# A change to a kernel

A Trainium2 kernel in raw Bass. Each change is traced through the code before it is run; then its result is given, and at the end why.

## The inputs

From the reference program:

~~~python
kernel_name = 'mk_perceiver_d1_seqx_r2_0a805f'
~~~

The reference program's inputs, by name, type and shape:

~~~text
x: float32 [64, 32, 512]
ctx_768: float32 [64, 257, 384]
L0_xattn_w_q: float32 [512, 1024]
L0_xattn_w_k: float32 [384, 1024]
L0_xattn_w_v: float32 [384, 1024]
L0_xattn_w_o: float32 [1024, 512]
L0_xattn_b_o: float32 [512]
L0_attn_w_attn: float32 [512, 1536]
L0_attn_w_proj: float32 [512, 512]
L0_attn_decay_raw: float32 [16]
L0_ffn_w1: float32 [512, 2048]
L0_ffn_b1: float32 [2048]
L0_ffn_w2: float32 [2048, 512]
L0_ffn_b2: float32 [512]
~~~

## The kernel

This version passes the check below. Parts that the changes do not touch are left out, as marked.

~~~python
from contextlib import ExitStack
import concourse.bass as bass
from concourse import mybir
F32 = mybir.dt.float32
F32R = mybir.dt.float32r
F16 = mybir.dt.float16
BF16 = mybir.dt.bfloat16
ALU = mybir.AluOpType
ACT = mybir.ActivationFunctionType
AX = mybir.AxisListType.X
P = 128
BANK = 512
QUAD = 32
HI, LO = 0, 1
# ... lines 15 to 17 left out
B, T, C = 64, 32, 512
S, CC = 257, 384
# ... lines 20 to 22 left out
ROWS = B * T
INNER = HX * DX
DMA = 16
class Room:
# ... lines 27 to 32 left out
    def sb(self, name, shape, dt=F32, side=None):
        return self.stack.enter_context(self.nc.sbuf_tensor(f"{self.name}_{name}", shape, dt, side=side))
    def ring(self, name, n, shape, dt=F32):
        return [self.sb(f"{name}{i}", shape, dt) for i in range(n)]
    def banks(self, name, n):
        t = self.stack.enter_context(
            self.nc.psum_tensor(f"{self.name}_bank_{name}", [P, n, BANK], F32))
        return [t[:, i, :] for i in range(n)]
    def sems(self, *names):
        made = [self.nc.alloc_semaphore(name=f"{self.name}_{n}") for n in names]
        self.used += made
        return made
    def sem_ring(self, name, n):
        return self.sems(*[f"{name}{i}" for i in range(n)])
def f32(ap):
    return ap.bitcast(F32)
def three(a, b):
    return [(a(HI), b(HI)), (a(HI), b(LO)), (a(LO), b(HI))]
def accumulate(e, out, terms):
    last = len(terms) - 1
    for n, (lhsT, rhs) in enumerate(terms):
        made = e.matmul(out, lhsT, rhs, start=n == 0, stop=n == last)
# ... lines 55 to 60 left out
        pattern=[[-1, P]], channel_multiplier=1).then_inc(ready, 1)
class Scaled:
    def __init__(self, room, ident, ident_ready, banks, moments, z=(), parts=None, side=None):
        self.ident, self.ident_ready, self.banks, self.moments = ident, ident_ready, banks, moments
# ... lines 65 to 69 left out
        self.steps, self.rooted, self.chain, self.turned, self.hi, self.lo = room.sems(
            "ln_steps", "ln_rooted", "ln_chain", "ln_turned", "ln_hi", "ln_lo")
    def part(self, j):
# ... lines 73 to 75 left out
    def guard(self, e, j=0):
        at = self.part(j)
        e.tensor_scalar(self.safe[:, at], self.moments[:, at, 1], EPS, None, ALU.add).then_inc(self.steps, 1)
    def finish(self, e, j=0):
        at, n = self.part(j), 7 * j
# ... lines 81 to 98 left out
    def scale(self, e, i, x):
        for j, (first, _) in enumerate(self.parts):
# ... lines 101 to 106 left out
    def turn(self, e, i):
# ... lines 108 to 111 left out
        if i >= len(self.banks):
            e.wait_ge(self.lo, i - len(self.banks) + 1)
        for k in range(C // P):
            made = e.transpose(bank[:, k * P:(k + 1) * P], z[:, k * P:(k + 1) * P], self.ident[:])
        made.then_inc(self.turned, 1)
    def high(self, e, i, zt, row):
        bank = self.banks[i % len(self.banks)].rearrange("p (k r) -> p k r", k=C // P)
        e.wait_ge(self.turned, i + 1)
        e.activation(zt[:, HI, :, row:row + P], bank, ACT.Copy).then_inc(self.hi, 1)
    def low(self, e, i, zt, row):
        bank = self.banks[i % len(self.banks)].rearrange("p (k r) -> p k r", k=C // P)
        e.wait_ge(self.hi, i + 1)
        e.tensor_tensor(zt[:, LO, :, row:row + P], bank, f32(zt[:, HI, :, row:row + P]),
                        ALU.subtract).then_inc(self.lo, 1)
class FirstRows:
    def __init__(self, nc, stack, ident, ident_ready, moments):
        room = stack.enter_context(Room(nc, "p4a"))
# ... lines 129 to 137 left out
class FirstProducts:
    def __init__(self, nc, stack, ident, ident_ready, moments):
        room = stack.enter_context(Room(nc, "p5a"))
        self.early = 4
        self.w1 = room.sb("w1", [P, 2, C // P, C], F32R, side="right")
        self.zt = room.sb("zt", [P, 2, C // P, self.early * P], F32R, side="right")
        self.norm = Scaled(room, ident, ident_ready, [], moments, parts=[(0, self.early), (self.early, ROWS // P)],
                           side="right")
        self.w_in, self.w_hi, self.w_lo = room.sems("w_in", "w_hi", "w_lo")
def cross_attention(nc, stack, ident, ident_ready, x_rows, w_q, w_k, w_v, w_o, b_o, ctx_dram, q_dram, o_dram,
                    x1_dram, moments, w_attn, w_proj):
    G = 512
    NR, NQ, KT, NM = G // P, ROWS // G, C // P, INNER // P
    GB = 8
    GR = GB * T
# ... lines 153 to 158 stand in the diff
    KEYS = SP * P
    SCALE = DX ** -0.5
    KO, NX = INNER // P, GR // P
    EARLY = 6
    with Room(nc, "p2") as room:
        def carve(within, name, shape, dt=F32):
            return within.enter_context(nc.sbuf_tensor(f"p2_{name}", shape, dt))
        with ExitStack() as first:
            wq = carve(first, "wq", [P, 2, KT, INNER], F32R)
            zts = [carve(first, f"zt{i}", [P, 2, KT, G], F32R) for i in range(2)]
            xs = [carve(first, f"x{i}", [P, C])[:] for i in range(4)]
            raw = [carve(first, f"raw{i}", [P, INNER])[:] for i in range(3)]
            wkr = carve(first, "wk_raw", [P, KC, INNER])
        with ExitStack() as second:
            qo = carve(second, "qo", [P, 2, KC, GB, HX, T], F32R)
        wattn = carve(stack, "wattn", [P, 2, KT, 3 * C], F32R)
        wproj = carve(stack, "wproj", [P, 2, KT, C], F32R)
        ahead = FirstRows(nc, stack, ident, ident_ready, moments)
        third = room.stack
        x1s = [carve(third, f"x1_{i}", [P, C]) for i in range(3)]
        carve(third, "gap", [P, 432])
        with ExitStack() as second:
            wk = carve(second, "wk", [P, 2, NM, CC], F32R)
        wo_early = carve(third, "wo_early", [P, 2, EARLY, C], F32R)
        with ExitStack() as second:
            quad = carve(second, "quad", [P, 2, 2, GR], F32R)
# ... lines 185 to 191 stand in the diff
        o_early, os_early = carve(third, "o_in0", [P, KO, GR]), carve(third, "o0", [P, 2, KO, GR], F32R)
        o_late, bias = carve(third, "o_in1", [P, KO, GR]), carve(third, "bias", [P, C])
        carve(third, "rest", [P, 384])
        with ExitStack() as second:
            wv = carve(second, "wv", [P, KC, HX, 2, DX], F32R)
        os_late = carve(third, "o1", [P, 2, KO, GR], F32R)
        carve(third, "rest_of_wv", [P, 2048])
        o_in, os_ = [o_early, o_late], [os_early, os_late]
        odd = room.sb("odd", [P, KC, B])
        probs_all = room.sb("probs", [P, 6 * S])
        probs = [probs_all[:, i * S:(i + 1) * S] for i in range(6)]
# ... lines 203 to 210 stand in the diff
        small = room.ring("small", 4, [P, 4])
        x_stats = room.ring("x_stats", 2, [P, 6])
        x_moments = room.sb("x_moments", [P, ROWS // P, 2])
        q_hi, q_lo = ([ctx[i][:].rearrange("p s k c -> p (s k c)")[:, j * G:(j + 1) * G] for j in range(3)]
                      for i in range(2))
        z = [probs_all[:, i * C:(i + 1) * C] for i in range(3)]
        b_score, b_mix = room.banks("score", 3), room.banks("mix", KC)
        b_probt, b_turn = (room.banks(n, 1)[0] for n in ("probt", "turn"))
        NS = len(b_score)
        NE = NS + 2 + KC
        TURN, PROBT, MIX = NS, NS + 1, NS + 2
        def edge_bank(g, j):
            at = j % NE
# ... lines 224 to 226 left out
        b_out = [*b_mix, b_score[2]]
        b_x1 = [edge_bank(NG, j) for j in range(3)]
        b_wk = [b_probt, b_turn]
        ready, = room.sems("exp_ready")
        norm = Scaled(room, ident, ident_ready, b_score[0:2], x_moments, z=z,
                      parts=[(g * NR, (g + 1) * NR) for g in range(NQ)])
        ahead.norm.banks = [b_turn]
        x_in, raw_in, q_out = (room.sem_ring(n, k) for n, k in (("x_in", 4), ("raw_in", 3), ("q_out", 3)))
        x_seen, wk_in, wq_hi, wq_pool, wq_dve, wv_hi, wv_lo = room.sems(
            "x_seen", "wk_in", "wq_hi", "wq_pool", "wq_dve", "wv_hi", "wv_lo")
        wk_turned, wk_hi, wk_lo = room.sems("wk_turned", "wk_hi", "wk_lo")
# ... lines 238 to 243 stand in the diff
            "scored", "topped", "exped", "inverted", "normal")
        probs_turned, probt_hi, probt_lo, mixed, out_hi, out_lo = room.sems(
            "probs_turned", "probt_hi", "probt_lo", "mixed", "out_hi", "out_lo")
        queried, qo_hi, qo_lo, qo_mid, qo_pool, valued, o_half, o_whole = room.sems(
# ... lines 248 to 250 left out
        bias_in, w_hi, w_lo, os_hi, os_lo, os_pool, put, biased, added, x1_seen = room.sems(
            "bias_in", "w_hi", "w_lo", "os_hi", "os_lo", "os_pool", "put", "biased", "added", "x1_seen")
        boundary, steps = [], []
        for g in range(NG + 1):
# ... lines 255 to 277 left out
        def after_boundary(e, g, bank):
            bank_is_free(e, [u for j, u in enumerate(boundary[g]) if j % NE == bank][-1])
        def before_boundary(e, g, j):
            if j >= NE:
                bank_is_free(e, boundary[g][j - NE])
            elif j < NS and g == 0:
                e.wait_ge(norm.lo, NQ * NR)
                e.wait_ge(lowered, NQ * NM)
# ... lines 286 to 292 stand in the diff
                e.wait_ge(probt_lo, 2 * g * GB)
            elif g == 0:
                e.wait_ge(lowered, NQ * NM - 4 + j - MIX + 1)
            else:
                e.wait_ge(out_lo, KC * (g * GB - 1) + j - MIX + 1)
# ... lines 298 to 301 left out
        blocks = [([head_rows(k // 2 * 4 + k % 2 + i) for i in (0, 2)], wo(k)) for k in range(KO)]
# ... lines 303 to 317 left out
        def outs_are_split(e, g):
            if g == 0:
                e.wait_ge(os_pool, KO // 4)
            e.wait_ge(os_lo, KO // 2 * (g + 1) - KO // 4)
        def load_block(e, k):
            if k == 0:
                e.wait_ge(queried, UNITS * NT * NG)
            if last_user(k) is not None:
                e.wait_ge(w_lo, last_user(k) + 1)
            rows = P // len(blocks[k][0])
            for i, source in enumerate(blocks[k][0]):
                e.dma_start(w_raw[buffer(k)][i * rows:(i + 1) * rows, :], source).then_inc(w_in[buffer(k)], DMA)
        def high_block(e, k):
            e.wait_ge(w_in[buffer(k)], DMA * pieces(k))
            e.activation(blocks[k][1][:, HI], w_raw[buffer(k)][:], ACT.Copy).then_inc(w_hi, 1)
# ... lines 333 to 336 left out
        def load_out(e, g):
            if g >= 2:
                outs_are_split(e, g - 2)
            if g == NG - 1:
                for i in range(2):
                    e.wait_ge(o_gone[i], DMA * NG * NT // 2)
            e.dma_start(o_in[g % 2][:], o_dram[:, g * GR:(g + 1) * GR].rearrange(
                "(k p) r -> p k r", p=P)).then_inc(o_got[g % 2], DMA)
        def high_out(e, g, i):
# ... lines 346 to 350 left out
            e.activation(os_[g % 2][:, HI, two, :], o_in[g % 2][:, two, :], ACT.Copy).then_inc(os_hi, 1)
        def low_out(e, g, i, done):
            e.wait_ge(os_hi, KO // 2 * g + i + 1)
            two = slice(2 * i, 2 * i + 2)
            e.tensor_tensor(os_[g % 2][:, LO, two, :], o_in[g % 2][:, two, :], f32(os_[g % 2][:, HI, two, :]),
                            ALU.subtract).then_inc(done, 1)
# ... lines 357 to 367 left out
        def sync(e):
# ... lines 369 to 376 left out
            def store_query(n, g, m):
                rows, cols = slice(m * P, (m + 1) * P), slice(g * G, (g + 1) * G)
                e.wait_ge(copied, n + 1)
# ... lines 380 to 389 stand in the diff
                    e.wait_ge(shifted, b)
                e.dma_start(odd_in[:], ctx_dram[b, KEYS:S, :].to_broadcast([P, CC])).then_inc(odd_got, DMA)
            def load_queries(g, t):
                tile, cols = quads[t % NQB], slice(g * GR, (g + 1) * GR)
                if t == 0:
                    for i in range(3):
                        e.wait_ge(q_out[i], 2 * DMA * len(range(i, (g * GR // G + 1) * NM, 3)))
                    if g > 0:
                        e.wait_ge(queried, UNITS * NT * g)
                elif t == NQB:
                    e.wait_ge(queried, UNITS * (g * NT + 1))
                elif g > 0:
                    e.wait_ge(mixed, KC * (g * GB - 1))
# ... lines 403 to 405 left out
            def store_values(g, t):
                e.wait_ge(o_whole, 2 * (g * NT + t + 1))
                e.dma_start(o_dram[2 * t * P:2 * (t + 1) * P, g * GR:(g + 1) * GR].rearrange(
                    "(s p) r -> p s r", p=P), o_out[t % 2]).then_inc(o_gone[t % 2], DMA)
            for i in range(NR):
# ... lines 411 to 420 stand in the diff
                    for k in range(KC):
                        weights_are_split(e, k + 3 if k + 3 < KT else k)
                        e.dma_start(raw[k], w_v[k * P:(k + 1) * P, :]).then_inc(raw_in[k], DMA)
# ... lines 424 to 428 left out
                if g == 1:
                    for t in range(NQB):
                        load_queries(0, t)
# ... lines 432 to 437 stand in the diff
                        store_values(g - 1, t)
                    elif t == 0:
                        load_queries(g, NQB)
# ... lines 441 to 446 stand in the diff
                        load_queries(g + 1, 1)
                        load_queries(g + 1, 2)
                    if g == NG - 1 and b % GB < EARLY:
                        load_block(e, b % GB)
                if g == NG - 1:
                    e.wait_ge(mixed, KC * B)
                    load_out(e, 0)
                    for k in range(EARLY, KO):
                        load_block(e, k)
            def load_rows(n):
                if n >= 3:
                    e.wait_ge(x1_gone[n % 3], DMA * (n // 3))
                    e.wait_ge(x1_seen, 2 * (n - 2))
                e.dma_start(x1s[n % 3][:], x_rows[n * P:(n + 1) * P, :]).then_inc(x1_got[n % 3], DMA)
            e.wait_ge(valued, 2 * NT * NG)
            load_out(e, 1)
            load_rows(0)
            e.dma_start(bias[:], b_o[None, :].to_broadcast([P, C])).then_inc(bias_in, DMA)
            load_rows(1)
            for g in range(NG):
                for k in later(g):
                    load_block(e, k)
                if g + 2 < NG:
                    load_out(e, g + 2)
                for n in range(g * NX, (g + 1) * NX):
                    e.wait_ge(added, n + 1)
                    e.dma_start(x1_dram[n * P:(n + 1) * P, :], x1s[n % 3][:]).then_inc(x1_gone[n % 3], DMA)
                    if n + 2 < NG * NX:
# ... lines 475 to 481 left out
            for i in range(3):
                e.wait_ge(x1_gone[i], DMA * len(range(i, NG * NX, 3)))
        def gpsimd(e):
# ... lines 485 to 487 left out
            def low_query_weights(k):
                e.wait_ge(wq_hi, k + 1)
                e.tensor_tensor(wq[:, LO, k, :], raw[k % 3], f32(wq[:, HI, k, :]), ALU.subtract).then_inc(wq_pool, 1)
            def split_query(g, t):
                n = g * NT + t
                hi, lo = (qo[:, s, 1, :, 4 * t:4 * t + 3:2, :].rearrange("p b h t -> p h b t") for s in (HI, LO))
                whole = plain[t % 2].rearrange("p (h b t) -> p h b t", h=2, b=GB)
                e.wait_ge(qo_hi, n * UNITS + ASIDE + 1)
                e.tensor_copy(hi, whole).then_inc(qo_mid, 1)
                e.wait_ge(qo_mid, n + 1)
                e.tensor_tensor(lo, whole, f32(hi), ALU.subtract).then_inc(qo_pool, 1)
            def low_value_weights(k):
                e.wait_ge(wv_hi, k + 1)
                e.tensor_tensor(wv[:, k, :, LO, :], raw[k].rearrange("p (h d) -> p h d", d=DX),
                                f32(wv[:, k, :, HI, :]), ALU.subtract).then_inc(wv_lo, 1)
# ... lines 503 to 511 left out
            def scale(b, tile):
# ... lines 513 to 542 left out
            for n in range(NG * NX):
                e.wait_ge(x1_got[n % 3], DMA * (n // 3 + 1))
                e.tensor_tensor(x1s[n % 3][:], x1s[n % 3][:], bias[:], ALU.add).then_inc(biased, 1)
# ... lines 546 to 549 left out
        def tensor(e):
# ... lines 551 to 557 left out
            def project_first():
                for k in range(KT):
                    weights_are_split(e, k)
                    for m in range(4):
                        for n, (a, b) in enumerate(((HI, HI), (HI, LO), (LO, HI))):
                            made = e.matmul(b_out[m], wq[:, a, k, m * P:(m + 1) * P], zts[0][:, b, k, :],
                                            start=k == 0 and n == 0, stop=k == KT - 1 and n == 2)
                        if k == KT - 1:
# ... lines 566 to 572 stand in the diff
                    made = e.transpose(b_wk[pair % 2][:, k * P:(k + 1) * P],
                                       wkr[:, k, pair * P:(pair + 1) * P], ident[:])
                made.then_inc(wk_turned, 1)
# ... lines 576 to 606 stand in the diff
                if gb == 0 and tile < NS:
# ... lines 608 to 619 stand in the diff
                else:
                    e.wait_ge(probt_lo, 2 * b + half)
                for i in range(2):
                    n = b * NT + 2 * half + i
                    e.wait_ge(normal, n + 1)
                    for s in range(SP):
                        at = s * 2 * P + i * P
                        made = e.transpose(b_probt[:, at:at + P], probs[n % 6][:, s * P:(s + 1) * P],
                                           ident[:])
                made.then_inc(probs_turned, 1)
            def mix(b, m):
# ... lines 631 to 636 left out
                else:
                    e.wait_ge(out_lo, KC * (b - 1) + m + 1)
# ... lines 639 to 641 left out
            def add_values(g, t, i, side, ks, bank):
                h, cols = 4 * t + 2 * i + side, slice(side * GR, (side + 1) * GR)
                for k in ks:
                    if h == 0:
                        e.wait_ge(out_lo, KC * (g * GB + GB - 1) + k + 1)
# ... lines 647 to 654 left out
            def project_values(g, t, j):
# ... lines 656 to 664 left out
                for u, (tile, i, bank) in enumerate(two):
# ... lines 666 to 668 left out
                    add_values(g, tile, i, 1, range(KC), bank).then_inc(valued, 1)
            def project_queries(g, t, j):
# ... lines 671 to 673 left out
                for m in range(KC):
# ... lines 675 to 678 left out
                    for i in range(2):
                        part = slice(i * GR, (i + 1) * GR)
                        for n, (a, b) in enumerate(((HI, HI), (HI, LO), (LO, HI))):
                            first = e.matmul(even[:, part], wk[top, a, 2 * t + i, cols], tile[top, b, i, :],
                                             start=n == 0, stop=n == 2)
                            second = e.matmul(odds[:, part], wk[low, a, 2 * t + i, cols], tile[low, b, i, :],
                                              start=n == 0, stop=n == 2)
                    first.then_inc(queried, 1)
                    second.then_inc(queried, 1)
            for i in range(NR):
                norm.turn(e, i)
            e.wait_ge(norm.lo, NR)
            project_first()
            for g in range(NQ):
                if g > 0:
                    e.wait_ge(norm.lo, NR * (g + 1))
                for m in range(4 if g == 0 else 0, NM):
                    project(g, m)
                    for i in turned_at(g, m):
                        norm.turn(e, i)
                    if g == 1:
# ... lines 700 to 707 stand in the diff
                        project_values(g - 1, t, j)
                    else:
                        project_queries(g, t, j)
# ... lines 711 to 727 stand in the diff
                    if not first:
                        mix(b - 1, 1)
                    if last:
                        turn_probs(b, 1)
                    if not first:
                        mix(b - 1, 2)
                    if last:
                        for m in range(KC):
                            mix(b, m)
            e.wait_ge(w_lo, KO)
            for g in range(NG):
                outs_are_split(e, g)
                for n in range(g * NX, (g + 1) * NX):
# ... lines 741 to 744 left out
                    rows = slice((n % NX) * P, (n % NX + 1) * P)
# ... lines 746 to 748 left out
                    if n in turned_at_tile:
                        if turned_at_tile[n] == 0:
                            after_boundary(e, NG, TURN)
                        ahead.norm.turn(e, turned_at_tile[n])
        def scalar(e):
            def high_query_weights(k):
                e.wait_ge(raw_in[k % 3], DMA * (k // 3 + 1))
                e.activation(wq[:, HI, k, :], raw[k % 3], ACT.Copy).then_inc(wq_hi, 1)
            def high_value_weights(k):
                e.wait_ge(raw_in[k], DMA * (len(range(k, KT, 3)) + 1))
# ... lines 759 to 771 stand in the diff
                if b == 0:
                    for i in range(3):
                        e.wait_ge(q_out[i], 2 * DMA * len(range(i, NQ * NM, 3)))
                e.wait_ge(shifted, b + 1)
                e.activation(ctx[b % 2][:, HI], ctx_in[b % 2][:], ACT.Copy).then_inc(ctx_hi, 1)
            def exponent(b, tile):
# ... lines 778 to 780 left out
                if tile == 0 and b > 0 and b % GB == 0:
                    e.wait_ge(o_gone[1], DMA * NT // 2 * (b // GB))
# ... lines 783 to 787 left out
            def high_probs(b, half):
                if half == 0 and b >= 2:
                    e.wait_ge(mixed, KC * (b - 1))
# ... lines 791 to 793 left out
                e.activation(probt[b % 2][:, HI, :, half * 2 * P:(half + 1) * 2 * P],
                             b_probt.rearrange("p (s r) -> p s r", s=SP), ACT.Copy).then_inc(probt_hi, 1)
            def high_mix(b, m):
                e.wait_ge(mixed, KC * b + m + 1)
                e.activation(qo[:, HI, m, b % GB, :, :].rearrange("p h t -> p (h t)"), b_mix[m],
                             ACT.Identity, bias=odd[:, m, b:b + 1]).then_inc(out_hi, 1)
            def half_value(g, t, j):
                n = g * NT + t
                if n >= 2:
                    e.wait_ge(o_gone[t % 2], DMA * (n // 2))
                for i, (low, high) in enumerate(((0, DX), (DX, 0))):
                    e.wait_ge(valued, 2 * n + i + 1)
                    e.activation(o_out[t % 2][low:low + DX, :, :].rearrange("p h r -> p (h r)"),
                                 edge_bank(g + 1, j + i)[high:high + DX, :], ACT.Copy).then_inc(o_half, 1)
            def high_query(g, t, j):
                if g > 0:
                    e.wait_ge(valued, ((g - 1) * NT + t + 1) * 2)
                for u in range(UNITS):
# ... lines 812 to 814 left out
                    if on_pool(n):
                        if g * NT + t >= 2:
                            e.wait_ge(qo_pool, g * NT + t - 1)
                        e.activation(plain[t % 2], bank, ACT.Copy).then_inc(qo_hi, 1)
                    else:
                        e.activation(
                            qo[:, HI, m, :, 4 * t + side:4 * t + side + 3:2, :].rearrange(
                                "p b h t -> p h b t"),
                            bank.rearrange("p (h b t) -> p h b t", h=2, b=GB), ACT.Copy).then_inc(qo_hi, 1)
# ... lines 824 to 829 left out
            for g in range(NQ):
                for m in range(NM):
# ... lines 832 to 835 left out
                    e.activation(q_hi[n % 3], b_out[n % 4], ACT.Copy).then_inc(copied, 1)
# ... lines 837 to 840 left out
                    if g == 0 and 1 <= m <= KC:
                        high_value_weights(m - 1)
                    if g == 1:
                        e.wait_ge(wk_turned, m + 1)
                        e.activation(wk[:, HI, m, :], b_wk[m % 2][:, 0:CC], ACT.Copy, scale=SCALE).then_inc(wk_hi, 1)
                    if g == 2 and m == 1:
# ... lines 847 to 852 stand in the diff
            e.activation(small[0][:, 3:4], f32(none[:, 0:1]), ACT.Exp).then_inc(ready, 1)
            for g in range(NG + 1):
                for kind, t, j in steps[g]:
# ... lines 856 to 859 left out
                    if g == NG and t == 1:
                        for k in range(EARLY, KO):
                            high_block(e, k)
                        for i in range(KO // 2):
# ... lines 864 to 866 left out
                for b in range(g * GB, (g + 1) * GB):
                    first, last, more = b == g * GB, b == (g + 1) * GB - 1, b + 1 < B
# ... lines 869 to 904 left out
        def vector(e):
            def stats(i):
                e.wait_ge(x_in[i % 4], DMA * (i // 4 + 1))
                e.bn_stats(x_stats[i % 2][:], xs[i % 4]).then_inc(x_seen, 1)
                e.wait_ge(x_seen, 2 * i + 1)
                e.bn_aggr(x_moments[:, i, :], x_stats[i % 2][:]).then_inc(x_seen, 1)
# ... lines 911 to 922 stand in the diff
                    e.wait_ge(normal, n - 3)
                e.wait_ge(scored, n + 1)
                e.tensor_reduce(small[n % 4][:, 0:1], b_score[n % NS][:, 0:S], AX, ALU.max,
# ... lines 926 to 930 left out
            def low_probs(b, half):
                e.wait_ge(probt_hi, 2 * b + half + 1)
                hi, lo = (probt[b % 2][:, s, :, half * 2 * P:(half + 1) * 2 * P] for s in (HI, LO))
                e.tensor_tensor(lo, b_probt.rearrange("p (s r) -> p s r", s=SP), f32(hi),
                                ALU.subtract).then_inc(probt_lo, 1)
            def low_mix(b, m):
                e.wait_ge(out_hi, KC * b + m + 1)
                hi, lo = (qo[:, s, m, b % GB, :, :].rearrange("p h t -> p (h t)") for s in (HI, LO))
                e.scalar_tensor_tensor(out=lo, in0=b_mix[m], scalar=odd[:, m, b:b + 1], in1=f32(hi),
                                       op0=ALU.add, op1=ALU.subtract).then_inc(out_lo, 1)
            def whole_value(g, t, j):
                for i, low in enumerate((0, DX)):
# ... lines 943 to 945 left out
                    e.tensor_tensor(both, edge_bank(g + 1, j + i)[mine, :], both, ALU.add).then_inc(o_whole, 1)
            def low_query(g, t, j):
                for u in range(UNITS):
# ... lines 949 to 952 left out
                    hi, lo = (qo[:, s, m, :, 4 * t + side:4 * t + side + 3:2, :].rearrange(
                        "p b h t -> p h b t") for s in (HI, LO))
                    e.tensor_tensor(
                        lo, edge_bank(g, j + u).rearrange("p (h b t) -> p h b t", h=2, b=GB),
                        f32(hi), ALU.subtract).then_inc(qo_lo, 1)
# ... lines 958 to 966 left out
            for g in range(NQ):
                for m in range(NM):
# ... lines 969 to 976 left out
                    e.tensor_tensor(q_lo[n % 3], b_out[n % 4], f32(q_hi[n % 3]), ALU.subtract).then_inc(lowered, 1)
# ... lines 978 to 980 left out
                        norm.low(e, i, zts[(g + 1) % 2], i % NR * P)
                    if g == 1:
                        e.wait_ge(wk_hi, m + 1)
# ... lines 984 to 991 stand in the diff
                        whole_value(g - 1, t, j)
                    else:
                        low_query(g, t, j)
                    if g == NG and t == 1:
                        for k in range(EARLY, KO):
                            low_block(e, k)
                        for i in range(KO // 4):
                            low_out(e, 0, i, os_lo)
                if g == NG:
# ... lines 1001 to 1006 stand in the diff
                        low_probs(b - 1, 1)
                    top(b, 1)
                    if more:
# ... lines 1010 to 1015 stand in the diff
                    if more:
                        low_turned(b + 1, 1)
                    if not first:
                        low_mix(b - 1, 0)
                    low_probs(b, 0)
                    if not first:
# ... lines 1022 to 1027 stand in the diff
                        for m in range(KC):
                            low_mix(b, m)
                    if g == NG - 1 and 1 <= b % GB <= EARLY:
                        low_block(e, b % GB - 1)
            for g in range(NG):
                if g + 1 < NG:
                    for i in range(KO // 2):
                        low_out(e, g + 1, i, os_lo)
                for n in range(g * NX, (g + 1) * NX):
                    e.wait_ge(put, n + 1)
                    e.wait_ge(biased, n + 1)
                    e.tensor_tensor(x1s[n % 3][:], b_x1[n % 3], x1s[n % 3][:], ALU.add).then_inc(added, 1)
# ... lines 1040 to 1059 left out
def self_attention(nc, ahead, after, x1_dram, wattn, wproj, decay_raw, w_1, x2_dram, x2_moments, ended):
    G = ahead.group
    NR, NT, KT = G // P, ROWS // P, C // P
    NB = P // T
    HG = P // DS
    NM = HS // HG
    SCALE = 1.0 / float(DS) ** 0.5
    parts = [slice(j * QUAD, (j + 1) * QUAD) for j in range(NB)]
    with Room(nc, "p4") as room:
# ... lines 1069 to 1086 left out
        after.norm.z = norm.z
        mm = room.banks("mm", 3)
        blocks = room.stack.enter_context(nc.psum_tensor("p4_bank_blocks", [P, NB, NM, HG, T], F32))
        y_in, y_out = (room.sem_ring(n, 3) for n in ("y_in", "y_out"))
        counted, decay_in, made, logged = room.sems("counted", "decay_in", "mask_made", "mask_logged")
        queried, q_hi, q_lo, keyed, k_hi, k_lo = room.sems("queried", "q_hi", "q_lo", "keyed", "k_hi", "k_lo")
        valued, v_hi, v_lo = room.sems("valued", "v_hi", "v_lo")
        scored, masked, topped, less, exped, summed, inverted, normal, flipped = room.sems(
# ... lines 1095 to 1110 left out
        def bank_is_free(e, kind, n):
            at = use_at[kind, n]
# ... lines 1113 to 1190 left out
        def tensor(e):
# ... lines 1192 to 1201 left out
            def project_values(n):
                rows = slice(n % NR * P, (n % NR + 1) * P)
# ... lines 1204 to 1207 left out
            def scores(t):
                g, rows = t // NR, slice(t % NR * P, (t % NR + 1) * P)
# ... lines 1210 to 1339 left out
        def vector(e):
            def low_slice(kind, s, tiles, seen, done):
                half = slice(2 * (s % 2), 2 * (s % 2) + 2)
                hi, lo = (tiles[s // 2 % 2][:, h, half, :].rearrange("p m r -> p (m r)") for h in (HI, LO))
# ... lines 1344 to 1432 left out
def feed_forward(nc, ahead, x2_dram, w_1, b_1, w_2, b_2, out_rows):
    G = 512
    NR, NG = G // P, ROWS // G
# ... lines 1436 to 1442 left out
    NT = NG * KF
    PAIR = QUAD + 1
    with Room(nc, "p5") as room:
# ... lines 1446 to 1451 left out
        minus, last, base, quarter, scratch = (
# ... lines 1453 to 1476 left out
        blocks = []
# ... lines 1478 to 1503 left out
        def x_is_in(e, kind, i):
            at = x_at[kind, i]
            e.wait_ge(x_in[at % len(xs)], DMA * (at // len(xs) + 1))
        norm.banks, norm.place = room.banks("turn", 1), lambda i: x_of("z", i)
        def sync(e):
# ... lines 1509 to 1530 left out
            at = 0
# ... lines 1532 to 1618 left out
        def scalar(e):
# ... lines 1620 to 1630 left out
            for n in range(NT + 1):
# ... lines 1632 to 1649 left out
                if n >= 1:
# ... lines 1651 to 1653 left out
                    e.activation(ht[(n - 1) % 2][:, HI, :], m_[(n - 1) % SETS][:], ACT.Identity,
                                 bias=minus[:]).then_inc(h_hi, 1)
# ... lines 1656 to 1723 left out
def build(nc, x, ctx_768, L0_xattn_w_q, L0_xattn_w_k, L0_xattn_w_v, L0_xattn_w_o, L0_xattn_b_o,
# ... lines 1725 to 1732 left out
    with ExitStack() as kept:
        x1_moments, x2_moments = (kept.enter_context(nc.sbuf_tensor(
            n, [P, ROWS // P, 2], F32)) for n in ("x1_moments", "x2_moments"))
        ident = kept.enter_context(nc.sbuf_tensor("ident", [P, P], F32))
# ... lines 1737 to 1749 left out
def kernel(**inputs):
# ... lines 1751 to 1756 left out
    for name in _INS:
        a = _np.ascontiguousarray(inputs[name])
        arrays[f"in_{name}_dram"] = a
        args.append(nc.dram_tensor(f"in_{name}_dram", a.shape, _mybir.dt.from_np(a.dtype), kind="ExternalInput").ap())
    for i, (shape, dtype) in enumerate(_OUTS):
        dt = _mybir.dt.from_np(_np.dtype(dtype))
        args.append(nc.dram_tensor(f"out_{i}_dram", shape, dt, kind="ExternalOutput").ap())
    build(nc, *args)
    r = _run(nc, [arrays], core_ids=[0])
    got = tuple(r.results[0][f"out_{i}_dram"] for i in range(len(_OUTS)))
    return got[0]
~~~

## The check

Each version is built for the chip and then run in the instruction-level simulator with its race detector on. The run must end, and the outputs must be finite and agree with the reference within bounds. A version can fail by a data race, a semaphore race, a deadlock, NaN or inf, wrong values, a read of memory that it has not written, or a refusal by the build. The simulator fills memory that was never written with NaN and refuses most reads of bytes that still belong to an earlier tile. The race detector takes semaphore waits and drains, with what follows from them, as order. Queue order serves between TensorE's matmuls and transposes, except in the row-tile case below; on another engine it does not order a compute instruction's write after an earlier compute instruction's read, whatever the distance. It also counts as data races, when nothing orders them, two engines on one PSUM bank and 32-partition quadrant, reads included; two matmuls from different row tiles of one tiling mode into one bank and quadrant; and two Pool instructions in which different Q7 cores both read or both write the same 16 partitions, the cores being counted from each operand's start partition. A wait on an engine's compute instruction covers its earlier compute instructions. Most reads of SBUF or PSUM bytes last written under another tensor's name are refused, padding included.

## Change 1, to the kernel above

~~~diff
--- before.py
+++ after.py
@@ -153,6 +153,7 @@
     KC = CC // P
     SP = S // P
     HT = P // T
+    NQD = P // QUAD
     NT = HX // HT
     NG = B // GB
     ROW = NT * P
@@ -185,7 +186,10 @@
             ctx_in = [carve(second, f"ctx_in{i}", [P, SP, CC]) for i in range(2)]
             odd_in = carve(second, "odd_in", [P, CC])
             ctx = [carve(second, f"ctx{i}", [P, 2, SP, CC], F32R) for i in range(2)]
-            ctxt = carve(second, "ctxt", [P, 2, 2, KC, KEYS], F32R)
+            ctxt = [carve(second, "ctxt0", [P, 2, KC, KEYS], F32R)]
+            with ExitStack() as boundaries:
+                o_first = carve(boundaries, "o_out", [P, 2, GR])
+            ctxt.append(carve(second, "ctxt1", [P, 2, KC, KEYS], F32R))
             probt = [carve(second, f"probt{i}", [P, 2, SP, ROW], F32R) for i in range(2)]
         w_raw = [carve(third, f"w_raw{i}", [P, C]) for i in range(4)]
         wo_late = carve(third, "wo_late", [P, 2, KO - EARLY, C], F32R)
@@ -203,8 +207,10 @@
         quads = [quad[:], *(probt[0][:].rearrange("p s k r -> p (s k r)")[:, i * 4 * GR:(i + 1) * 4 * GR].rearrange(
             "p (s u r) -> p s u r", s=2, u=2) for i in range(2))]
         NQB = len(quads)
-        none = room.sb("none", [P, P], F32R)
-        o_out = [room.sb("o_out", [P, 2, GR])[:], probs_all[:, 4 * S:4 * S + 2 * GR].rearrange(
+        none = room.sb("none", [P, 2], F32R)
+        blocks_in = room.sb("blocks_in", [P, SP * NQD, KC, QUAD])
+        odd_minus = room.sb("odd_minus", [P, KC, B])
+        o_out = [o_first[:], probs_all[:, 4 * S:4 * S + 2 * GR].rearrange(
             "p (h r) -> p h r", h=2)]
         plain = [probs_all[:, i * 2 * GR:(i + 1) * 2 * GR] for i in range(2)]
         x1_stats = room.ring("x1_stats", 2, [P, 6])
@@ -238,6 +244,7 @@
         projected, copied, lowered = room.sems("projected", "copied", "lowered")
         none_set, odds_got, odds_turned, odds_out = room.sems("none_set", "odds_got", "odds_turned", "odds_out")
         ctx_got, q_got, o_gone = (room.sem_ring(n, k) for n, k in (("ctx_got", 2), ("q_got", NQB), ("o_gone", 2)))
+        blocks_got, = room.sems("blocks_got")
         odd_got, shifted, turned, ctxt_hi, ctxt_lo, ctx_hi, ctx_lo = room.sems(
             "odd_got", "shifted", "turned", "ctxt_hi", "ctxt_lo", "ctx_hi", "ctx_lo")
         scored, topped, exped, inverted, normal = room.sems(
@@ -286,7 +293,7 @@
             elif j < NS:
                 e.wait_ge(exped, NT * g * GB)
             elif j == TURN:
-                e.wait_ge(ctxt_lo, 2 * min(g * GB + 1, B))
+                e.wait_ge(ctxt_lo, KC * min(g * GB + 1, B))
             elif j == PROBT and g == 0:
                 e.wait_ge(wk_lo, NM)
             elif j == PROBT:
@@ -380,10 +387,16 @@
                 e.dma_start(q_dram[HI, rows, cols], f32(q_hi[n % 3])).then_inc(q_out[n % 3], DMA)
                 e.wait_ge(lowered, n + 1)
                 e.dma_start(q_dram[LO, rows, cols], f32(q_lo[n % 3])).then_inc(q_out[n % 3], DMA)
+            def load_blocks(b):
+                if b >= 1:
+                    e.wait_ge(turned, KC * b)
+                for q in range(NQD):
+                    e.dma_start(blocks_in[q * QUAD:(q + 1) * QUAD, :, :, :].rearrange("p i j c -> p i (j c)"),
+                                ctx_dram[b, 0:KEYS, q * KC * QUAD:(q + 1) * KC * QUAD].rearrange(
+                                    "(i p) n -> p i n", p=QUAD)).then_inc(blocks_got, DMA)
             def load_context(b):
                 if b >= 2:
                     e.wait_ge(ctx_lo, b - 1)
-                    e.wait_ge(turned, 2 * (b - 1))
                 e.dma_start(ctx_in[b % 2][:], ctx_dram[b, 0:KEYS, :].rearrange(
                     "(s p) c -> p s c", p=P)).then_inc(ctx_got[b % 2], DMA)
                 if b >= 1:
@@ -411,10 +424,13 @@
                 load_x(i)
             for k in range(KT):
                 load_query_weights(k)
-            e.dma_start(wkr[:], w_k.rearrange("(k p) n -> p k n", p=P)).then_inc(wk_in, DMA)
+            for q in range(NQD):
+                e.dma_start(wkr[q * QUAD:(q + 1) * QUAD], w_k[q * KC * QUAD:(q + 1) * KC * QUAD, :].rearrange(
+                    "(j c) n -> c j n", c=QUAD)).then_inc(wk_in, DMA)
             for i in range(NR, 2 * NR):
                 load_x(i)
             e.dma_start(ctx_in[1][0:B, 0, :], ctx_dram[:, KEYS, :]).then_inc(odds_got, DMA)
+            load_blocks(0)
             load_context(0)
             for g in range(NQ):
                 if g == 0:
@@ -432,6 +448,7 @@
                 if g == 2:
                     e.wait_ge(odds_turned, 1)
                     load_context(1)
+            load_blocks(1)
             for g in range(NG + 1):
                 for kind, t, _ in steps[g]:
                     if kind == "o":
@@ -441,6 +458,7 @@
                 for b in range(g * GB, (g + 1) * GB if g < NG else 0):
                     if b + 2 < B:
                         load_context(b + 2)
+                        load_blocks(b + 2)
                     if b % GB == GB - 2 and g + 1 < NG:
                         load_queries(g + 1, 0)
                     if b % GB == GB - 1 and g + 1 < NG:
@@ -566,7 +584,7 @@
                             made.then_inc(projected, 1)
             def turn_weights(pair):
                 if pair == 0:
-                    e.wait_ge(wk_in, DMA)
+                    e.wait_ge(wk_in, NQD * DMA)
                 if pair >= 2:
                     e.wait_ge(wk_lo, pair - 1)
                 for k in range(KC):
@@ -576,31 +594,17 @@
             def turn_odds():
                 e.wait_ge(odds_got, DMA)
                 e.wait_ge(wk_lo, NM)
+                rows = ctx_in[1][0:B, 0, :]
+                by_block = rows.rearrange("b (q j c) -> b j q c", j=KC, c=QUAD)
                 for k in range(KC):
-                    made = e.transpose(b_turn[:, k * B:(k + 1) * B], ctx_in[1][0:B, 0, k * P:(k + 1) * P],
-                                       ident[0:B, 0:B])
+                    e.transpose(b_turn[:, k * B:(k + 1) * B], rows[:, k * P:(k + 1) * P], ident[0:B, 0:B])
+                    made = e.transpose(b_turn[:, (KC + k) * B:(KC + k + 1) * B], by_block[:, k], ident[0:B, 0:B])
                 made.then_inc(odds_turned, 1)
-            def turn_context(b, part):
-                blocks = (0, 1) if part == 0 else (2,)
-                if part == 0:
-                    e.wait_ge(shifted, b + 1)
-                if part == 0 and b % GB == 1:
-                    after_boundary(e, b // GB, TURN)
-                elif b == 0 and part == 0:
-                    e.wait_ge(odds_out, 1)
-                elif 2 * b + part > 0:
-                    e.wait_ge(ctxt_lo, 2 * b + part)
-                for k in blocks:
-                    for s in range(SP):
-                        at = (k % 2) * KEYS + s * P
-                        made = e.transpose(b_turn[:, at:at + P], ctx_in[b % 2][:, s, k * P:(k + 1) * P],
-                                           ident[:])
-                made.then_inc(turned, 1)
             def scores(b, tile):
                 g, n, gb = b // GB, b * NT + tile, b % GB
                 heads = slice(tile * HT, (tile + 1) * HT)
                 if tile == 0:
-                    e.wait_ge(ctxt_lo, 2 * (b + 1))
+                    e.wait_ge(ctxt_lo, KC * (b + 1))
                 if gb == 0:
                     e.wait_ge(qo_lo, low_count((g * NT + tile + 1) * UNITS - 1))
                     e.wait_ge(qo_pool, g * NT + tile + 1)
@@ -608,12 +612,13 @@
                     after_boundary(e, g, tile)
                     if n == 0:
                         e.wait_ge(none_set, 1)
-                    e.matmul(b_score[n % NS][:, KEYS:KEYS + 2], none[:], none[:, 0:2], start=True, stop=True)
+                    e.matmul(b_score[n % NS][:, KEYS:KEYS + 2], wv[:, 0, 0, :, :].rearrange("p s d -> p (s d)"), none[:],
+                             start=True, stop=True)
                 else:
                     e.wait_ge(exped, n - NS + 1)
                 accumulate(e, b_score[n % NS][:, 0:KEYS], [x for k in range(KC) for x in three(
                     lambda h, k=k: qo[:, h, k, gb, heads, :].rearrange("p h t -> p (h t)"),
-                    lambda h, k=k: ctxt[:, b % 2, h, k, :])]).then_inc(scored, 1)
+                    lambda h, k=k: ctxt[b % 2][:, h, k, :])]).then_inc(scored, 1)
             def turn_probs(b, half):
                 if b % GB == 0 and half == 0:
                     after_boundary(e, b // GB, PROBT)
@@ -700,8 +705,6 @@
                         turn_weights(m)
                     if g == 2 and m == 0:
                         turn_odds()
-            turn_context(0, 0)
-            turn_context(0, 1)
             for g in range(NG + 1):
                 for kind, t, j in steps[g]:
                     if kind == "o":
@@ -711,17 +714,13 @@
                 if g == NG:
                     break
                 for b in range(g * GB, (g + 1) * GB):
-                    first, last, more = b == g * GB, b == (g + 1) * GB - 1, b + 1 < B
+                    first, last = b == g * GB, b == (g + 1) * GB - 1
                     scores(b, 0)
                     if not first:
                         turn_probs(b - 1, 1)
-                    if more:
-                        turn_context(b + 1, 0)
                     scores(b, 1)
                     scores(b, 2)
                     scores(b, 3)
-                    if more:
-                        turn_context(b + 1, 1)
                     if not first:
                         mix(b - 1, 0)
                     turn_probs(b, 0)
@@ -759,13 +758,16 @@
                 e.activation(wv[:, k, :, HI, :], raw[k].rearrange("p (h d) -> p h d", d=DX),
                              ACT.Copy).then_inc(wv_hi, 1)
             def high_turned(b, part):
-                blocks = slice(0, 2) if part == 0 else slice(2, 3)
+                if part == 0 and b == 0:
+                    e.wait_ge(odds_out, 2)
                 if part == 0 and b >= 2:
                     e.wait_ge(scored, NT * (b - 1))
-                e.wait_ge(turned, 2 * b + part + 1)
-                wide = (2 - part) * KEYS
-                e.activation(ctxt[:, b % 2, HI, blocks, :].rearrange("p k s -> p (k s)"),
-                             b_turn[:, 0:wide], ACT.Copy).then_inc(ctxt_hi, 1)
+                if part == 0 and b % GB == 1 and b > GB:
+                    e.wait_ge(o_gone[0], DMA * NT // 2 * (b // GB))
+                for k in (0, 1) if part == 0 else (2,):
+                    e.wait_ge(turned, KC * b + k + 1)
+                    e.activation(ctxt[b % 2][:, HI, k, :], b_turn[:, (k % 2) * KEYS:(k % 2 + 1) * KEYS],
+                                 ACT.Identity, bias=odd_minus[:, k, b:b + 1]).then_inc(ctxt_hi, 1)
             def high_context(b):
                 if b >= 2:
                     e.wait_ge(mixed, KC * (b - 1))
@@ -847,6 +849,8 @@
                         e.wait_ge(odds_turned, 1)
                         e.activation(odd[:].rearrange("p k b -> p (k b)"), b_turn[:, 0:KC * B],
                                      ACT.Copy).then_inc(odds_out, 1)
+                        e.activation(odd_minus[:].rearrange("p k b -> p (k b)"), b_turn[:, KC * B:2 * KC * B],
+                                     ACT.Copy, scale=-1.0).then_inc(odds_out, 1)
             high_turned(0, 0)
             high_turned(0, 1)
             e.wait_ge(none_set, 1)
@@ -911,12 +915,25 @@
             def low_query_weights(k):
                 e.wait_ge(wq_hi, k + 1)
                 e.tensor_tensor(wq[:, LO, k, :], raw[k % 3], f32(wq[:, HI, k, :]), ALU.subtract).then_inc(wq_dve, 1)
+            def turn_context(b, part):
+                for k in (0, 1) if part == 0 else (2,):
+                    if b == 0 and k == 0:
+                        e.wait_ge(odds_out, 2)
+                    elif b % GB == 1 and k == 0:
+                        after_boundary(e, b // GB, TURN)
+                    elif k != 1:
+                        e.wait_ge(ctxt_lo, KC * b + k)
+                    if k == 0:
+                        e.wait_ge(blocks_got, NQD * DMA * (b + 1))
+                    e.transpose(b_turn[:, (k % 2) * KEYS:(k % 2 + 1) * KEYS].rearrange("p (i c) -> p i c", c=QUAD),
+                                blocks_in[:, :, k, :]).then_inc(turned, 1)
             def low_turned(b, part):
-                blocks = slice(0, 2) if part == 0 else slice(2, 3)
-                e.wait_ge(ctxt_hi, 2 * b + part + 1)
-                wide = (2 - part) * KEYS
-                hi, lo = (ctxt[:, b % 2, s, blocks, :].rearrange("p k s -> p (k s)") for s in (HI, LO))
-                e.tensor_tensor(lo, b_turn[:, 0:wide], f32(hi), ALU.subtract).then_inc(ctxt_lo, 1)
+                for k in (0, 1) if part == 0 else (2,):
+                    e.wait_ge(ctxt_hi, KC * b + k + 1)
+                    e.scalar_tensor_tensor(
+                        out=ctxt[b % 2][:, LO, k, :], in0=b_turn[:, (k % 2) * KEYS:(k % 2 + 1) * KEYS],
+                        scalar=odd_minus[:, k, b:b + 1], in1=f32(ctxt[b % 2][:, HI, k, :]), op0=ALU.add,
+                        op1=ALU.subtract).then_inc(ctxt_lo, 1)
             def top(b, tile):
                 n = b * NT + tile
                 if n >= 4:
@@ -984,8 +1001,9 @@
                         e.scalar_tensor_tensor(out=wk[:, LO, m, :], in0=b_wk[m % 2][:, 0:CC], scalar=SCALE,
                                                in1=f32(wk[:, HI, m, :]), op0=ALU.mult,
                                                op1=ALU.subtract).then_inc(wk_lo, 1)
-            low_turned(0, 0)
-            low_turned(0, 1)
+            for part in range(2):
+                turn_context(0, part)
+                low_turned(0, part)
             for g in range(NG + 1):
                 for kind, t, j in steps[g]:
                     if kind == "o":
@@ -1001,6 +1019,8 @@
                     break
                 for b in range(g * GB, (g + 1) * GB):
                     first, last, more = b == g * GB, b == (g + 1) * GB - 1, b + 1 < B
+                    if first:
+                        turn_context(b + 1, 0)
                     top(b, 0)
                     invert(b, 0)
                     if not first:
@@ -1010,6 +1030,8 @@
                         low_turned(b + 1, 0)
                     top(b, 2)
                     invert(b, 1)
+                    if more:
+                        turn_context(b + 1, 1)
                     top(b, 3)
                     invert(b, 2)
                     invert(b, 3)
@@ -1022,6 +1044,8 @@
                         low_mix(b - 1, 1)
                     if last:
                         low_probs(b, 1)
+                    if not last and b + 2 < B:
+                        turn_context(b + 2, 0)
                     if not first:
                         low_mix(b - 1, 2)
                     if last:
~~~

### Trace

1. Hunks in order.
 - `NQD = P // QUAD` = 4.
 - `ctxt` becomes two tensors. `o_first` is carved and released between them.
 - `none` shrinks to [P,2]; `blocks_in` and `odd_minus` are new; `o_out[0]` moves to `o_first`.
 - New semaphore `blocks_got`; the boundary wait on `ctxt_lo` counts KC per batch.
 - Sync: `load_blocks`, the `turned` wait leaves `load_context`, and `wkr` loads in four DMAs.
 - Tensor: `turn_odds` adds three transposes; `turn_context` is removed; `scores` uses `wv` as the zero matmul's stationary operand.
 - Scalar: `high_turned` works per k with bias `odd_minus`, plus a second `odds_out` increment.
 - Vector: new `turn_context` (32x32 transposes into `b_turn`), `low_turned` per k, new call sites.

2. Shapes. SP = 257//128 = 2, KEYS = 256, KC = 3, GR = 256. `scores(b, 3)` and the two halves give NT = 4, so HX = 16, INNER = 1024, KO = 8, NG = 8.

3. Is the new contraction order consistent? `blocks_in[q*32+p, i, j, c]` holds ctx row i*32+p, column q*96+j*32+c. Transposing each 32x32 block puts column q*96+k*32+c on partition q*32+c, with keys at i*32+p, in natural order. `wkr` partition q*32+c, index j, holds w_k row q*96+j*32+c, the same order. `by_block[:, k]` gives `odd_minus` that order too. `mix` keeps natural `ctx`, `odd` and `wv`. The algebra agrees.

4. Can `blocks_got` be met by the wrong load? Each load adds 4*16 = 64. `load_blocks(1)` waits `turned` >= 3, which vector reaches after waiting for 64; `load_blocks(9)` waits 27, after vector waited for 576. Only one load is in flight, so the full count covers it. `wk_in` at 64 is likewise the total of its four DMAs. The removed `turned` wait in `load_context` guarded transposes that read `ctx_in`. Those are gone, and `ctx_lo` still protects its remaining printed readers.

5. Does the schedule close a cycle? Vector turns (1,0) in b=0 because `first`, then (1,1), then (2,0) at the end of b=0. At b=6 it turns (8,0), at b=7 (8,1) and not (9,0); b=8 turns (9,0). The boundary at g=1 waits `ctxt_lo` >= 27, i.e. batch 8 complete. At b=62 no (64,0) is attempted. Sync's `load_blocks(9)` at b=7 needs only (8,1), which vector issues in b=7. No cycle shows in the printed lines.

6. Zero matmul: is `wv` defined at n=0? `scores` first waits `ctxt_lo` >= 3, which leads through `ctxt_hi` to scalar, after its `high_value_weights` calls. The low half is Pool's; the wait on `qo_pool` >= 1 covers earlier Pool instructions. The Pool call order is in left-out lines. The stationary shape is 2*64 = 128 columns, both operands are F32R, and zeros times finite weights give zeros.

7. Now `b_turn`, one 512-word bank. Vector runs, for b=0, part 0:
 `for k in (0, 1) if part == 0 else (2,):`
 At k=0 it waits `odds_out` >= 2 and `blocks_got` >= 64, transposes into `b_turn[:, 0:256]` and raises `turned` to 1. At k=1 every branch is skipped: b == 0 needs k == 0, b % GB == 1 needs k == 0, and `elif k != 1` is false. So the second transpose writes `b_turn[:, 256:512]` with no wait.
 Is scalar held until both are done? `high_turned(0, 0)` runs `e.wait_ge(turned, KC * b + k + 1)`, which for k=0 is `turned` >= 1. It then reads `b_turn[:, 0:KEYS]`. Nothing orders this read against vector's k=1 transpose. The columns are disjoint, but both accesses cover all four quadrants of one bank. The Trainium skill's PSUM page says that two engines on one bank and quadrant collide even at disjoint columns, and that protection must be by bank and quadrant. This is a conflict at batch 0. The old code incremented `turned` once after all transposes of a part, so it had no such gap.

8. Does the reader side have the same gap? Vector's `low_turned(0, 0)` at k=0 waits `ctxt_hi` >= 1 and reads the bank. Scalar at k=1 waits only `turned` >= 2 and reads the same bank. Scalar k=1 against vector low k=0 is unordered, and a read against a read counts. For k=2 the wait `ctxt_lo` >= KC*b+2 closes the reuse. The pair (0,1) recurs at every batch: at b=9, `turned` >= 29 releases scalar's k=1 read while vector's k=0 read in `low_turned` may be running.

9. Does `o_first` survive its new place? Offsets in words from `quad`: `quad` 0..1024, `ctx_in` to 2560, `odd_in` to 2944, `ctx` to 6016, `ctxt0` to 7552, `o_first` 7552..8064. The third-stage tensors: `w_raw` to 2048, `wo_late` to 4096, `o_early` to 6144, `os_early` 6144..10240. Both chains end at 13184, which supports the layout. Ordinary groups are covered: `high_turned(9,0)` waits `o_gone[0]` >= 32, the two stores of group 0, before writing `ctxt1`.
 The last boundary is different. `os_early` HI spans 6144..8192, so `o_first` falls in its chunks 5 to 7. In the printed vector loop the group-0 split runs at `g == NG and t == 1`, and scalar has the matching block there (the body of its KO//2 loop is left out, presumably `high_out`). `half_value` at t=2 then writes `o_out[0]` over chunks of `os_early` that the output projection still needs. The t=0 store of `o_first` is also not seen to be waited for. This is a second fault, much later than batch 0.

10. Other operands. The vector transpose moves fp32 from SBUF into PSUM, a 4-byte write, which VectorE may make. `odd_minus` is a [P,1] fp32 scalar written before `odds_out` reaches 2; scalar and vector both wait for 2, and later vector uses follow. The transpose with a [64,4,32] input has 128 columns; whether the builder takes the three-dimensional form is not shown, a small build risk.

11. Weighing: the `b_turn` conflict depends on no left-out line, exists on every schedule and appears at batch 0, before the `os_early` overlap. That overlap could show as a race or as a refused read, but only in the last boundary. The forecast is a data race on the PSUM bank `b_turn` between scalar's reads and vector's k=1 transpose.

Verdict before the run: it fails with a data race (chance of passing: 4 in 100).

### Result

The version was refused by the build.

~~~text
AssertionError: matmul: the stationary operand (lhsT) lowers to [[768, 64], [96, 4], [1, 32]], which must be a [K, M] pattern with exactly one free dimension (got 3 dims including the partition dim); slice or rearrange lhsT so its free dims merge (the compiler back end: "RHS AP can only have one free dimension")
  line 1763, in build: wattn, wproj, ahead, ended = cross_attention(
  line 1078, in cross_attention: block.tensor(tensor)
  line 707, in tensor: turn_odds()
  line 601, in turn_odds: made = e.transpose(b_turn[:, (KC + k) * B:(KC + k + 1) * B], by_block[:, k], ident[0:B, 0:B])
~~~

## Trying a fix

The build refuses the second transpose of `turn_odds`. Its lhsT is `by_block[:, k]`, lowered to `[[768, 64], [96, 4], [1, 32]]`: 64 batches at the row pitch of `ctx_in`, four blocks 96 words apart and 32 columns in each. Since 96 is not 32, the two free dimensions cannot merge, and a stationary operand may have only one. The added `by_block = rows.rearrange(...)` set this off. Rearranging cannot help while `rows` has natural order; the repair must put each k's 128 columns together in SBUF. Three more DMAs write them into the second half of `ctx_in[1]`, as `wkr` is permuted by its loads, and `odds_got` must count four DMAs. This keeps full 128-column transposes and the block order of `odd_minus`. The new stationary slice of `wv` in `scores` is contiguous, 2 by 64, and merges.

~~~diff
--- before.py
+++ after.py
@@ -431,4 +431,8 @@
                 load_x(i)
             e.dma_start(ctx_in[1][0:B, 0, :], ctx_dram[:, KEYS, :]).then_inc(odds_got, DMA)
+            for k in range(KC):
+                e.dma_start(ctx_in[1][0:B, 1, k * P:(k + 1) * P].rearrange("b (q c) -> b q c", c=QUAD),
+                            ctx_dram[:, KEYS, :].rearrange("b (q j c) -> b j q c", j=KC, c=QUAD)[:, k]).then_inc(
+                                odds_got, DMA)
             load_blocks(0)
             load_context(0)
@@ -593,11 +597,12 @@
                 made.then_inc(wk_turned, 1)
             def turn_odds():
-                e.wait_ge(odds_got, DMA)
+                e.wait_ge(odds_got, (KC + 1) * DMA)
                 e.wait_ge(wk_lo, NM)
                 rows = ctx_in[1][0:B, 0, :]
-                by_block = rows.rearrange("b (q j c) -> b j q c", j=KC, c=QUAD)
+                by_block = ctx_in[1][0:B, 1, :]
                 for k in range(KC):
                     e.transpose(b_turn[:, k * B:(k + 1) * B], rows[:, k * P:(k + 1) * P], ident[0:B, 0:B])
-                    made = e.transpose(b_turn[:, (KC + k) * B:(KC + k + 1) * B], by_block[:, k], ident[0:B, 0:B])
+                    made = e.transpose(b_turn[:, (KC + k) * B:(KC + k + 1) * B], by_block[:, k * P:(k + 1) * P],
+                                       ident[0:B, 0:B])
                 made.then_inc(odds_turned, 1)
             def scores(b, tile):
~~~

Each stationary operand is now 128 adjacent words, so this refusal should go. `load_context(1)` waits for `odds_turned` before it overwrites both halves of `ctx_in[1]`, and the wait for 64 covers all four loads. No space is added. The vector transpose's three-dimensional form is still untried, and steps 7 and 8 expect a bank conflict on `b_turn` that the refusal hid. That conflict makes a pass unlikely. Chance of passing: 7 in 100.

The patched version failed with a data race.

~~~text
PsumBankConflict: PSUM bank conflict (core 0): Activation READ(p2_bank_turn) and the earlier DVE WRITE(p2_bank_turn) both use PSUM bank 7, partitions 0-31, and nothing orders them: the earlier instruction is DVE instruction #123 and engine Activation is only synchronized with DVE instructions through #122. Two engines may not access one 2048-byte PSUM bank within the same 32-partition quadrant at the same time, reads included and whether or not their bytes overlap (here partitions 0-127 on DVE and 0-127 on Activation): the bank is one single-ported RAM per partition and the hardware does not arbitrate. On trn2 the NEFF runs to completion and NRT reports TRAINIUM_NC_ERROR_TYPE_PSUM_COLLISION (NRT_EXEC_COMPLETED_WITH_ERR, code 1004), a colliding read can return corrupted data and a colliding Activation or DVE write is mostly dropped; measured for every pairing of a PE write, an Activation read or write and a DVE read or write in one block, clean across quadrants and across banks. Order the two with a semaphore wait, or put them on different banks. (neuron-cc's scheduler fences such pai
~~~

### A second try, on top of the first

The refusal is gone, and the conflict of steps 7 and 8 shows behind it. Activation's read of `p2_bank_turn` is ordered only through DVE #122, while #123 writes the bank. The wait `turned` >= 1 in `high_turned` covers the k=0 transpose; the k=1 transpose follows freely. The added `KC * b + k + 1` sets this off, and in `low_turned` it lets both engines read together. A repair must pass the whole bank: `part + 2` waits for two blocks, or the third. Step 9's fault is mended as well: `o_first`, words 7552 to 8064, lies in `os_early` HI, 6144 to 8192, likely split at t=1 before t=2 reuses `o_first`. Both engines' split moves to `NT - 1`, with scalar waiting for every store from `o_out[0]`. Moving scalar's alone, with its wait, would block vector at `low_out`.

~~~diff
--- before.py
+++ after.py
@@ -771,5 +771,5 @@
                     e.wait_ge(o_gone[0], DMA * NT // 2 * (b // GB))
                 for k in (0, 1) if part == 0 else (2,):
-                    e.wait_ge(turned, KC * b + k + 1)
+                    e.wait_ge(turned, KC * b + part + 2)
                     e.activation(ctxt[b % 2][:, HI, k, :], b_turn[:, (k % 2) * KEYS:(k % 2 + 1) * KEYS],
                                  ACT.Identity, bias=odd_minus[:, k, b:b + 1]).then_inc(ctxt_hi, 1)
@@ -867,7 +867,8 @@
                     else:
                         high_query(g, t, j)
-                    if g == NG and t == 1:
+                    if g == NG and t == NT - 1:
                         for k in range(EARLY, KO):
                             high_block(e, k)
+                        e.wait_ge(o_gone[0], DMA * NG * NT // 2)
                         for i in range(KO // 2):
                             high_out(e, 0, i)
@@ -935,5 +936,5 @@
             def low_turned(b, part):
                 for k in (0, 1) if part == 0 else (2,):
-                    e.wait_ge(ctxt_hi, KC * b + k + 1)
+                    e.wait_ge(ctxt_hi, KC * b + part + 2)
                     e.scalar_tensor_tensor(
                         out=ctxt[b % 2][:, LO, k, :], in0=b_turn[:, (k % 2) * KEYS:(k % 2 + 1) * KEYS],
@@ -1016,5 +1017,5 @@
                     else:
                         low_query(g, t, j)
-                    if g == NG and t == 1:
+                    if g == NG and t == NT - 1:
                         for k in range(EARLY, KO):
                             low_block(e, k)
~~~

For part 0 the bank now passes from both transposes to both scalar reads and then to both vector reads; part 1 and the next batch follow through `ctxt_lo`. No new cycle shows: vector issues both transposes before it waits, and the store at t=2 needs nothing from the moved split. The risks are the left-out step order, Pool's share of the split, and other reuse of memory in the last boundary. A pass is somewhat more likely than not. Chance of passing: 57 in 100.

The patched version passed the check.

The pass confirms that ordering both `b_turn` blocks before each handover cures the conflict; it was not run on a chip. "must pass the whole bank" is too strong, as semaphore waits that let the two engines use the bank in turn, block by block, would do; so, likely, is try 1's "must put each k's 128 columns together", as transposes of 32 columns may do, which was not tried. The step 9 edit guessed at left-out lines, and no run tested it alone.

## Why change 1 failed

The rule comes from the message: the stationary operand of a TensorE matmul must be a [K, M] pattern with exactly one free dimension, and the data of `e.transpose` is that operand. Before the change `turn_odds` passed only `ctx_in[1][0:B, 0, k * P:(k + 1) * P]`, one run of adjacent words.

The second fault falls under the Trainium skill's PSUM page: two engines may not be on one bank and quadrant at once, reads and disjoint columns included. Before the change TensorE raised `turned` once per part.

On a chip. The build refuses this version, so no program exists and nothing reaches a chip.

The trace in hindsight. Step 3 checked only the order of the values in `by_block[:, k]`. Step 10 did reach the operand that failed, as the [64,4,32] input, but called its three-dimensional form "a small build risk" and did not test whether its free dimensions merge. Step 11 left that risk out of its weighing, so its forecast missed the build refusal. Both steps of the pattern can be computed from the printed rearrange.

Step 7 holds: once the refusal was mended, the first try's run reported the conflict on `b_turn`. No run reported step 8's pairs by themselves, but the printed waits leave them unordered, and the patched version orders them too. Step 11's "exists on every schedule" holds only for the missing order, which permits an overlap in time and does not force one.

Step 9's overlap of `o_first` with `os_early` was never reported by a run. The patched version moves the split and adds a wait for the stores, so its pass does not show whether the printed order would have failed.

To carry over. When a change hands a rearranged view to a matmul or transpose as the stationary operand, write out its steps and counts and check that the free dimensions merge into one before tracing any ordering.
